# A change to a kernel

A Trainium2 kernel in Tile for eight cores. Each change is traced through the code before it is run; then its result is given, and at the end why.

## The inputs

From the reference program:

~~~python
kernel_name = 'mk_adaln_d2_jaxref_r8_f9ac0c'
~~~

The reference program's inputs, by name, type and shape, before any split over the cores:

~~~text
L0_attn_J: bfloat16 [4, 1024, 128]
L0_attn_W_Q: bfloat16 [128, 128]
L0_attn_W_K: bfloat16 [128, 128]
L0_attn_gamma: bfloat16 [128]
L0_attn_beta: bfloat16 [128]
L0_ffn_gate_w: bfloat16 [8, 128]
L0_ffn_gate_b: bfloat16 [8]
L0_ffn_w1: bfloat16 [8, 128, 512]
L0_ffn_b1: bfloat16 [8, 512]
L0_ffn_w2: bfloat16 [8, 512, 128]
L0_ffn_b2: bfloat16 [8, 128]
L0_c: bfloat16 [4, 128]
L0_wmod: bfloat16 [128, 768]
L1_attn_W_emb: bfloat16 [2048, 128]
L1_attn_W_anchor: bfloat16 [64, 64]
L1_attn_W_out: bfloat16 [128, 1024]
L1_attn_b_out: bfloat16 [128]
L1_ffn_w1_w: bfloat16 [512, 128]
L1_ffn_w1_s: bfloat16 [512]
L1_ffn_w2_w: bfloat16 [512, 128]
L1_ffn_w2_s: bfloat16 [512]
L1_ffn_h1_w: bfloat16 [512, 512]
L1_ffn_h1_s: bfloat16 [512]
L1_ffn_h2_w: bfloat16 [512, 512]
L1_ffn_h2_s: bfloat16 [512]
L1_ffn_w3_w: bfloat16 [128, 512]
L1_ffn_w3_s: bfloat16 [128]
L1_c: bfloat16 [4, 128]
L1_wmod: bfloat16 [128, 768]
~~~

## The kernel

This version passes the check below. Lines that stand in the diff are not repeated here, as marked.

~~~python
import math
from contextlib import ExitStack
import concourse.bass as bass
import concourse.tile as tile
from concourse import mybir
from concourse.libnrt import PhysicalAddress, get_dma_mask_from_physical, logical_to_physical_core_id
from concourse.masks import make_identity
F32 = mybir.dt.float32
BF16 = mybir.dt.bfloat16
ALU = mybir.AluOpType
ACTF = mybir.ActivationFunctionType
AX = mybir.AxisListType
EPS = 1e-5
GROUP = [list(range(8))]
DEL = 0.125
CST = 1.0 / (128.0 * DEL)
def input_shard_spec():
    ab = ("core_a", "core_b", "hbm")[:2]
    return {
        "L0_attn_J": (ab, None, None),
        "L0_c": (ab, None),
        "L1_c": (ab, None),
    }
def kernel(tc: tile.TileContext, ins: dict, outs: list) -> None:
    nc = tc.nc
    with ExitStack() as es:
        es.enter_context(nc.allow_low_precision("bf16 activations"))
        es.enter_context(nc.allow_non_contiguous_dma("small loads"))
        cp = es.enter_context(tc.tile_pool(name="const", bufs=1))
        wp = es.enter_context(tc.tile_pool(name="work", bufs=1))
        sp = es.enter_context(tc.tile_pool(name="small", bufs=2))
        rp = es.enter_context(tc.tile_pool(name="rot", bufs=3))
        front = ExitStack()
        pools = [front.enter_context(tc.tile_pool(name="psumf", bufs=1, space=bass.MemoryType.PSUM))]
        V, A, G, P = nc.vector, nc.scalar, nc.gpsimd, nc.tensor
        def pu():
            return pools[-1].tile([128, 1024], F32, name="pu", bufs=3)
        def py():
            return pools[-1].tile([128, 512], F32, name="py", bufs=8 if len(pools) == 1 else 2)
        def pyb():
            return pools[-1].tile([128, 1024], BF16, name="py", bufs=8 if len(pools) == 1 else 2)
        def sc_(a, b):
            return slice(a * b, a * b + b)
        J = ins["L0_attn_J"]
        crow = cp.tile([1, 2, 128], BF16, name="crow")
        wmod = [cp.tile([128, 768], BF16, name=f"wmod{l}") for l in range(2)]
        A.dma_start(out=crow[:, 0, :], in_=ins["L0_c"][:, :])
        A.dma_start(out=wmod[0][:], in_=ins["L0_wmod"][:, :])
        S_ = nc.sync
        half = S_.partition_id() % 2
        x0 = wp.tile([128, 8, 128], BF16, name="x0")
        for i in range(2):
            off = half * 512 if i == 0 else (1 - half) * 512
            S_.dma_start(out=x0[:, i * 4 : i * 4 + 4, :],
                         in_=J[0, bass.ds(off, 512), :].rearrange("(p t) d -> p t d", t=4))
        wq = cp.tile([128, 128], BF16, name="wq")
# ... lines 57 to 91 stand in the diff
        S_.dma_start(out=stageB[1:2, :], in_=row("L1_ffn_w3_s"))
        for i, k in enumerate(["w1_s", "w2_s", "h1_s", "h2_s"]):
            S_.dma_start(out=stageB[2 + 4 * i : 6 + 4 * i, :], in_=row("L1_ffn_" + k))
        fw = cp.tile([128, 2, 4, 128], BF16, name="fw")
        fh = cp.tile([128, 2, 4, 512], BF16, name="fh")
        fw3 = cp.tile([128, 512], BF16, name="fw3")
        for i, k in enumerate(["w1_w", "w2_w"]):
            S_.dma_start(out=fw[:, i, :, :], in_=ins["L1_ffn_" + k][:, :].rearrange("(c p) i -> p c i", p=128))
        for i, k in enumerate(["h1_w", "h2_w"]):
            S_.dma_start(out=fh[:, i, :, :], in_=ins["L1_ffn_" + k][:, :].rearrange("(c p) i -> p c i", p=128))
        S_.dma_start(out=fw3[:], in_=ins["L1_ffn_w3_w"][:, :])
        ones = cp.tile([128, 512], BF16, name="ones")
        V.memset(ones[:], 1.0)
        one11 = cp.tile([1, 1], BF16, name="one11")
        V.memset(one11[:], 1.0)
        warm = cp.tile([1, 1], F32, name="warm")
        A.activation(warm[:], one11[:], ACTF.Gelu)
        ident = cp.tile([128, 128], BF16, name="ident")
        make_identity(nc, ident[:])
        mhalf = cp.tile([128, 8], F32, name="mhalf")
# ... lines 112 to 127 stand in the diff
            for _ in range(n):
# ... lines 129 to 145 stand in the diff
                    P.matmul(cl[:, j : j + 1], lhsT=wmod[l][:, sc_(j, 128)], rhs=sc[:, s_ : s_ + 1],
# ... lines 147 to 172 stand in the diff
                self.st, self.mv, self.ve, self.rs, self.nb = (t_("st_", [T, 6]), t_("mv_", [T, 2]), t_("ve_", [T]),
# ... lines 174 to 189 stand in the diff
                V.tensor_scalar(out, self.src(t), self.mv[:, t, 0:1], self.rs[:, t : t + 1], ALU.subtract, ALU.mult)
# ... lines 191 to 211 stand in the diff
        A.copy(Mm[:], Mm_p[:, 0:128])
        Z_p = py()
# ... lines 214 to 241 stand in the diff
            P.transpose(hT_p[:, sc_(t, 128)], h0[:, t, :], ident[:])
# ... lines 243 to 285 stand in the diff
        gg0 = cp.tile([128, 128], F32, name="gg0")
        A.copy(gg0[:], rw_p[:, 0:128])
        gb0h = cp.tile([128, 128], BF16, name="gb0h")
        A.copy(gb0h[:], rw_p[:, 128:256])
        xf = py()
        P.matmul(xf[:], lhsT=ident[:], rhs=x0[:, 0:4, :].rearrange("p t d -> p (t d)"), start=True, stop=False)
        P.matmul(xf[:], lhsT=ones[:, 0:128], rhs=bt(dg0[:, 1, :], 4), start=False, stop=True)
        dga1 = cp.tile([128, 128], BF16, name="dga1")
        Wc0 = cp.tile([128, 1024], BF16, name="Wc0")
        Wc = cp.tile([128, 1024], BF16, name="Wc")
        woT = cp.tile([128, 8, 128], BF16, name="woT")
        U0 = cp.tile([128, 16, 128], BF16, name="U0")
        U = cp.tile([128, 16, 128], BF16, name="U")
        def prep_wab():
            wa_p = pyb()
            P.transpose(wa_p[0:64, 0:64], wanc[:], ident[0:64, 0:64])
            P.transpose(wa_p[64:128, 64:128], wanc[:], ident[0:64, 0:64])
            A.mul(wab[0:64, 0:64], wa_p[0:64, 0:64], 0.125)
            A.mul(wab[64:128, 64:128], wa_p[64:128, 64:128], 0.125)
        def prep_wc0(i):
            u = py()
            for k in range(4):
                P.matmul(u[:, sc_(k, 128)], lhsT=wemb[:, i * 4 + k, :], rhs=wab[:], start=True, stop=True)
            A.copy(Wc0[:, sc_(i, 512)], u[:])
        def prep_wc(i):
            u = py()
            P.matmul(u[:], lhsT=MTa1[:], rhs=Wc0[:, sc_(i, 512)], start=True, stop=True)
            A.copy(Wc[:, sc_(i, 512)], u[:])
        def prep_wo(i):
            u = py()
            for k in range(4):
                P.matmul(u[:, sc_(k, 128)], lhsT=wout[:, sc_(i * 4 + k, 128)], rhs=dga1[:], start=True, stop=True)
            A.copy(woT[:, sc_(i, 4), :].rearrange("p k o -> p (k o)"), u[:])
        def prep_u0(i, q):
            u = py()
            for k in range(4):
                h = i * 8 + k * 2 + q
                r = sc_(q, 64)
# ... lines 324 to 334 stand in the diff
        Lc = LN(4, "c", lambda t: x1[:, t, :])
        xn1 = wp.tile([128, 4, 128], BF16, name="xn1")
        h1T = wp.tile([128, 512], BF16, name="h1T")
        def center(t):
            V.scalar_tensor_tensor(an[:, t, :], in0=Lb.src(t), scalar=Lb.mv[:, t, 0:1], in1=gg0[:], op0=ALU.subtract,
                                   op1=ALU.mult)
# ... lines 341 to 393 stand in the diff
        gss = [None] * 8
# ... lines 395 to 411 stand in the diff
        top = sp.tile([128, 4, 8], F32, name="top")
        idx = sp.tile([128, 4, 8], mybir.dt.uint32, name="idx")
        for t in range(4):
            V.max(top[:, t, :], g[:, t, :])
        dd = sp.tile([128, 4], F32, name="dd")
        V.tensor_tensor(dd[:], top[:, :, 1], top[:, :, 0], ALU.subtract)
        ex = sp.tile([128, 4], F32, name="ex")
        G.tensor_tensor(ex[:], ebase[:], dd[:], ALU.pow)
        for e in range(2, 8):
            scale_w2(e)
        b2s = cp.tile([8, 128], BF16, name="b2s")
        V.tensor_tensor(b2s[:], b2[:], gb0h[0:8, :], ALU.mult)
        for t in range(4):
            V.max_index(idx[:, t, :], top[:, t, :], g[:, t, :])
        idf = sp.tile([128, 4, 8], F32, name="idf")
        V.tensor_copy(idf[:], idx[:])
        w01 = sp.tile([128, 4, 2], F32, name="w01")
        V.tensor_scalar(w01[:, :, 0], ex[:], 1.0, None, ALU.add)
        V.reciprocal(w01[:, :, 0], w01[:, :, 0])
        V.tensor_tensor(w01[:, :, 1], ex[:], w01[:, :, 0], ALU.mult)
        wt = wp.tile([128, 4, 8], F32, name="wt")
        wt2 = wp.tile([128, 4, 8], F32, name="wt2")
        for w_, j in ((wt, 0), (wt2, 1)):
            V.tensor_tensor(w_[:], iota8[:].unsqueeze(1).to_broadcast([128, 4, 8]),
                            idf[:, :, j : j + 1].to_broadcast([128, 4, 8]), ALU.is_equal)
            V.tensor_tensor(w_[:], w_[:], w01[:, :, j : j + 1].to_broadcast([128, 4, 8]), ALU.mult)
        V.tensor_tensor(wt[:], wt[:], wt2[:], ALU.add)
        wtb = wp.tile([128, 4, 8], BF16, name="wtb")
        V.tensor_copy(wtb[:], wt[:])
        x2 = wp.tile([128, 4, 128], F32, name="x2")
        Ld = LN(4, "d", lambda t: x2[:, t, :])
        def down_mm(e, y, ts):
            for t in ts:
                for c in range(4):
                    P.matmul(y[:, sc_(t, 128)], lhsT=gss[e][:, c, sc_(t, 128)], rhs=W2s[:, e * 4 + c, :],
                             start=(c == 0), stop=(c == 3))
        def down_acc(e, y, ts):
            for t in ts:
                V.scalar_tensor_tensor(x2[:, t, :], in0=y[:, sc_(t, 128)], scalar=wt[:, t, e : e + 1],
                                       in1=(x1 if e == 0 else x2)[:, t, :], op0=ALU.mult, op1=ALU.add)
        dgs = cp.tile([128, 17, 128], BF16, name="dgs")
        fwT = cp.tile([128, 2, 512], BF16, name="fwT")
        fhT = cp.tile([128, 2, 4, 512], BF16, name="fhT")
        fw3T = cp.tile([128, 4, 128], BF16, name="fw3T")
        bob = cp.tile([128, 128], BF16, name="bob")
        def prep_dgs():
            p = pyb()
            P.transpose(p[:, 0:18], stageB[:], ident[0:18, 0:18])
            colB = cp.tile([128, 19], F32, name="colB")
            V.tensor_copy(colB[:, 0:18], p[:, 0:18])
            V.tensor_tensor(colB[:, 18:19], colB[:, 1:2], g1[:, 1:2], ALU.mult)
            for i in range(17):
                G.tensor_scalar(dgs[:, i, :], ident[:], colB[:, 2 + i : 3 + i], None, ALU.mult)
            G.tensor_copy(bob[:], colB[:, 0:1].to_broadcast([128, 128]))
        def prep_fw():
            u = pu()
            for i in range(2):
                for c in range(4):
                    P.matmul(u[:, i * 512 + c * 128 : i * 512 + (c + 1) * 128], lhsT=fw[:, i, c, :],
                             rhs=dgs[:, i * 4 + c, :], start=True, stop=True)
            A.copy(fwT[:].rearrange("p a b -> p (a b)"), u[:])
        def prep_fh(l, i2):
            u = pu()
            for i in range(2):
                for c in range(4):
                    P.matmul(u[:, i * 512 + c * 128 : i * 512 + (c + 1) * 128], lhsT=fh[:, l, c, sc_(i2 * 2 + i, 128)],
                             rhs=dgs[:, 8 + l * 4 + c, :], start=True, stop=True)
            A.copy(fhT[:, l, i2 * 2 : i2 * 2 + 2, :].rearrange("p a b -> p (a b)"), u[:])
        def prep_fw3():
            u = pu()
            for i in range(4):
                P.matmul(u[:, sc_(i, 128)], lhsT=fw3[:, sc_(i, 128)], rhs=dgs[:, 16, :], start=True, stop=True)
            A.copy(fw3T[:].rearrange("p a b -> p (a b)"), u[:, 0:512])
        for e in range(7):
            y = py()
            down_mm(e, y, range(4))
            if e < 6:
                ups(e + 2)
            down_acc(e, y, range(4))
            if e == 0:
                wT_p = pyb()
                for t in range(4):
                    P.transpose(wT_p[0:8, sc_(t, 128)], wtb[:, t, :], ident[:])
                wT = wp.tile([8, 512], BF16, name="wT")
                V.tensor_copy(wT[:], wT_p[0:8, 0:512])
            if e == 1:
                bp = py()
                for t in range(4):
                    P.matmul(bp[:, sc_(t, 128)], lhsT=wT[:, sc_(t, 128)], rhs=b2s[:], start=True, stop=True)
                V.tensor_tensor(x2[:], x2[:], bp[:].rearrange("p (t d) -> p t d", t=4), ALU.add)
# ... lines 502 to 516 stand in the diff
        h2T = wp.tile([128, 4, 128], BF16, name="h2T")
# ... lines 518 to 524 stand in the diff
                P.transpose(p[:, sc_(t, 128)], h2[:, t, :], ident[:])
            A.copy(h2T[:, 2 * i : 2 * i + 2, :].rearrange("p a b -> p (a b)"), p[:, i * 256 : i * 256 + 256])
        Ls, nms, Es = [None] * 4, [None] * 4, [None] * 4
        def lg_mm(t):
            L = pu()
            Ls[t] = L
            for q in range(2):
                P.matmul(L[:, sc_(q, 512)], lhsT=h2T[:, t, :], rhs=Wc[:, sc_(q, 512)], start=True, stop=True)
        def lg_max(t):
# ... lines 534 to 546 stand in the diff
            A.activation(E[:].rearrange("p h a -> p (h a)"), Ls[t][:], ACTF.Exp)
        def norm(t):
            E = Es[t]
            z1 = sp.tile([128, 16, 32], BF16, name="z1")
            V.tensor_tensor(z1[:], E[:, :, 0:32], E[:, :, 32:64], ALU.add)
            Z = sp.tile([128, 16], F32, name="Z", bufs=4)
            V.tensor_reduce(Z[:], z1[:], AX.X, ALU.add)
            R = sp.tile([128, 16], F32, name="R", bufs=4)
            V.reciprocal(R[:], Z[:])
            (V if t == 3 else G).tensor_tensor(attn[:, t, :].rearrange("p (h a) -> p h a", a=64), E[:],
                                               R[:].unsqueeze(2).to_broadcast([128, 16, 64]), ALU.mult)
        def accum(t):
            for q in range(2):
                P.matmul(TT[:, sc_(q, 512)], lhsT=h2[:, t, :], rhs=attn[:, t, sc_(q, 512)], start=(t == 0), stop=(t == 3))
        def atrans(t):
            p = pyb()
            for k in range(8):
                P.transpose(p[:, sc_(k, 128)], attn[:, t, sc_(k, 128)], ident[:])
            A.copy(aT[:, t, :, :].rearrange("p k n -> p (k n)"), p[:])
        shape_h2(0)
        lg_mm(0)
        shape_h2(1)
# ... lines 569 to 582 stand in the diff
        TT = pu()
        accum(0)
        atrans(0)
        norm(2)
        accum(1)
        atrans(1)
        norm(3)
        accum(2)
        accum(3)
        order.close()
        order.enter_context(tc.manual_schedule(engines={ET.PE, ET.Activation, ET.DVE}))
        mineF = wp.tile([128, 512], F32, name="mineF")
        mine = mineF[:].bitcast(BF16)
        theirsF = wp.tile([128, 512], F32, name="theirsF")
        theirs = theirsF[:].bitcast(BF16)
        A.copy(mine[:, 0:512], TT[:, 0:512])
        V.tensor_copy(mine[:, 512:1024], TT[:, 512:1024])
        with tc.collective(replica_groups=GROUP, alternate_barrier_sems=True, shared_outs=[theirsF[:]], sems=1) as cc:
            for arm in tc.SwitchCoreId([mybir.EngineType.Pool], n=128):
                peer = PhysicalAddress.from_phys(logical_to_physical_core_id(arm.logical ^ 1, arm.node_id_4),
                                                 node_id=arm.node_id_4)
                cc.remote_dma(theirsF[:], mineF[:], remote_sem=cc.sems[0], pid=peer.pnc, routing_id=peer.rid,
                              dma_engine_mask=0xFFFF)
            cc.wait_inc(cc.sems[0], 16, acquire=[theirsF[:]])
        P_p = pu()
        S_p = py()
        def anchors(s_, src):
            for k in range(8):
                P.matmul(S_p[:, k : k + 1], lhsT=src[:, sc_(k, 128)], rhs=cst_c[:], start=(s_ == 0 and k == 0),
                         stop=(s_ == 1 and k == 7), skip_group_check=True)
            for k in range(8):
                for j in range(2):
                    P.matmul(P_p[64 * j : 64 * j + 64, sc_(k, 128)], lhsT=src[:, sc_(2 * k + j, 64)], rhs=U[:, 2 * k + j, :],
                             start=(s_ == 0 and k % 4 == 0), stop=(s_ == 1 and k % 4 == 3), skip_group_check=True)
# ... lines 617 to 633 stand in the diff
        h3T = wp.tile([128, 512], BF16, name="h3T")
        Le = LN(4, "e", lambda t: x3[:, t, :])
        for i in range(2):
            yp = py()
            for t in (2 * i, 2 * i + 1):
                P.matmul(yp[:, sc_(t, 128)], lhsT=bob[:], rhs=dga1[:], start=True, stop=False)
                for k in range(8):
# ... lines 641 to 647 stand in the diff
        f2 = wp.tile([128, 2, 4, 256], BF16, name="f2")
        f3 = wp.tile([128, 2, 4, 256], BF16, name="f3")
        fl = lambda ap: ap.rearrange("p c n -> p (c n)")
        sgs = [None, None]
        def ffn_norm(i):
            p = pyb()
            for t in (2 * i, 2 * i + 1):
                Le.plain(xn3[:, t, :], t)
                P.transpose(p[:, sc_(t, 128)], xn3[:, t, :], ident[:])
# ... lines 657 to 664 stand in the diff
            for c in range(4):
                P.matmul(b_p[:, sc_(c, 256)], lhsT=fwT[:, 1, sc_(c, 128)], rhs=h3T[:, sc_(i, 256)], start=True, stop=True)
            s_ = sp.tile([128, 1024], BF16, name="s_")
            A.activation(s_[:], a_p[:], ACTF.Silu)
# ... lines 669 to 681 stand in the diff
        outv = outs[0].rearrange("b n d -> (b n d)").rearrange("(r p f) -> p r f", r=8, p=128)
        def ffn_out(i, cc):
            o_p = py()
            for t in range(2):
                for c in range(4):
# ... lines 687 to 707 stand in the diff
        ffn_gate(0)
        ffn_in(1)
        ffn_gate(1)
        ffn_h(0, 0, f1, f2)
        ffn_h(1, 0, f1, f2)
        ffn_h(0, 1, f2, f3)
        ffn_h(1, 1, f2, f3)
        with tc.collective(replica_groups=GROUP, alternate_barrier_sems=True, shared_outs=[every[:]], sems=2) as cc:
            ffn_out(0, cc)
            ffn_out(1, cc)
        order.close()
~~~

## The check

Each version is built for the chip and then run in the instruction-level simulator with its race detector on. The run must end, and the outputs must be finite and agree with the reference within bounds. A version can fail by a data race, a semaphore race, a deadlock, NaN or inf, wrong values, a read of memory that it has not written, or a refusal by the build. The simulator fills memory that was never written with NaN and refuses most reads of bytes that still belong to an earlier tile. Tile gives a tile its slot at its first write; tiles of one tag take their slots in the order in which the code first writes them, while other ready work may be reordered; a deadlock over slots is found when the kernel is built.

## Change 1, to the kernel above

~~~diff
--- before.py
+++ after.py
@@ -57,35 +57,34 @@
         wk = cp.tile([128, 128], BF16, name="wk")
         S_.dma_start(out=wq[:], in_=ins["L0_attn_W_Q"][:, :])
         S_.dma_start(out=wk[:], in_=ins["L0_attn_W_K"][:, :])
-        b1r = cp.tile([1, 4096], BF16, name="b1r")
-        S_.dma_start(out=b1r[:], in_=ins["L0_ffn_b1"][:, :].rearrange("e h -> (e h)").rearrange("(o n) -> o n", o=1))
-        W1 = cp.tile([128, 8, 512], BF16, name="W1")
-        def load_w1(e):
-            S_.dma_start(out=W1[:, e : e + 4, :], in_=ins["L0_ffn_w1"][e : e + 4, :, :].rearrange("e d h -> d e h"))
-        load_w1(0)
-        stageA = cp.tile([10, 128], BF16, name="stageA")
+        stageA = cp.tile([42, 128], BF16, name="stageA")
         stageB = cp.tile([18, 128], BF16, name="stageB")
         row = lambda k: ins[k][:].rearrange("(c p) -> c p", p=128)
         S_.dma_start(out=stageA[0:1, :], in_=row("L0_attn_gamma"))
         S_.dma_start(out=stageA[1:2, :], in_=row("L0_attn_beta"))
+        S_.dma_start(out=crow[:, 1, :], in_=ins["L1_c"][:, :])
         S_.dma_start(out=stageA[2:10, :], in_=ins["L0_ffn_gate_w"][:, :])
-        load_w1(4)
-        S_.dma_start(out=crow[:, 1, :], in_=ins["L1_c"][:, :])
-        gbr = cp.tile([1, 8], BF16, name="gbr")
-        S_.dma_start(out=gbr[:], in_=ins["L0_ffn_gate_b"][:].rearrange("(o d) -> o d", o=1))
+        S_.dma_start(out=stageA[10:42, :], in_=ins["L0_ffn_b1"][:, :].rearrange("e (c p) -> (e c) p", p=128))
+        S_.dma_start(out=wmod[1][:], in_=ins["L1_wmod"][:, :])
         wanc = cp.tile([64, 64], BF16, name="wanc")
         S_.dma_start(out=wanc[:], in_=ins["L1_attn_W_anchor"][:, :])
-        S_.dma_start(out=wmod[1][:], in_=ins["L1_wmod"][:, :])
         wout = cp.tile([128, 1024], BF16, name="wout")
         S_.dma_start(out=wout[:], in_=ins["L1_attn_W_out"][:, :])
+        W1 = cp.tile([128, 8, 512], BF16, name="W1")
+        def load_w1(e):
+            S_.dma_start(out=W1[:, e : e + 4, :], in_=ins["L0_ffn_w1"][e : e + 4, :, :].rearrange("e d h -> d e h"))
         wemb = cp.tile([128, 16, 128], BF16, name="wemb")
         wembr = ins["L1_attn_W_emb"][:, :].rearrange("(k p) c -> p k c", p=128)
         S_.dma_start(out=wemb[:, 0:8, :], in_=wembr[:, 0:8, :])
+        load_w1(0)
         S_.dma_start(out=wemb[:, 8:16, :], in_=wembr[:, 8:16, :])
+        gbr = cp.tile([1, 8], BF16, name="gbr")
+        S_.dma_start(out=gbr[:], in_=ins["L0_ffn_gate_b"][:].rearrange("(o d) -> o d", o=1))
+        load_w1(4)
         W2 = cp.tile([128, 8, 4, 128], BF16, name="W2")
         for e in range(0, 8, 4):
-            S_.dma_start(out=W2[:, e : e + 4, :, :].rearrange("p e c d -> p e (c d)"),
-                         in_=ins["L0_ffn_w2"][e : e + 4, :, :].rearrange("e (p c) d -> p e (c d)", c=4))
+            S_.dma_start(out=W2[:, e : e + 4, :, :].rearrange("p e c d -> p (e c) d"),
+                         in_=ins["L0_ffn_w2"][e : e + 4, :, :].rearrange("e (c p) d -> p (e c) d", p=128))
         b2 = cp.tile([8, 128], BF16, name="b2")
         S_.dma_start(out=b2[:], in_=ins["L0_ffn_b2"][:, :])
         S_.dma_start(out=stageB[0:1, :], in_=row("L1_attn_b_out"))
@@ -112,16 +111,14 @@
         G.memset(mhalf[:], -0.5)
         ebase = cp.tile([128, 4], F32, name="ebase")
         G.memset(ebase[:], math.e)
-        cst_r = cp.tile([1, 128], BF16, name="cst_r")
-        V.memset(cst_r[:], CST)
         cst_c = cp.tile([128, 1], BF16, name="cst_c")
         V.memset(cst_c[:], CST)
         wab = cp.tile([128, 128], BF16, name="wab")
-        V.memset(wab[:], 0.0)
+        G.memset(wab[:], 0.0)
         iota8 = cp.tile([128, 8], F32, name="iota8")
         G.iota(iota8[:], pattern=[[1, 8]], base=0, channel_multiplier=0, allow_small_or_imprecise_dtypes=True)
         sel = cp.tile([16, 16, 64], BF16, name="sel")
-        V.memset(sel[:], 1.0)
+        G.memset(sel[:], 1.0)
         G.affine_select(out=sel[:], in_=sel[:], pattern=[[1, 16], [0, 64]], compare_op=ALU.is_equal, fill=0.0,
                         base=0, channel_multiplier=-1)
         def heat(ap, n):
@@ -129,17 +126,23 @@
                 P.matmul(ap, lhsT=ones[:, 0:128], rhs=ones[:], start=True, stop=True)
         def bt(ap, n):
             return ap.unsqueeze(1).to_broadcast([128, n, 128])
+        def run(*lists):
+            lists = [list(l) for l in lists]
+            while any(lists):
+                for l in lists:
+                    if l:
+                        l.pop(0)()
         def mods_pe(l):
             cl = py()
             P.matmul(cl[:, 6:7], lhsT=crow[:, l, :], rhs=one11[:], start=True, stop=True)
             th = sp.tile([128, 1], F32, name="th")
             A.activation(th[:], cl[:, 6:7], ACTF.Tanh, scale=0.5)
             scf = sp.tile([128, 1], F32, name="scf")
-            V.scalar_tensor_tensor(scf[:], in0=th[:], scalar=1.0, in1=cl[:, 6:7], op0=ALU.add, op1=ALU.mult)
             sc = sp.tile([128, 2], BF16, name="sc")
-            V.tensor_copy(sc[:, 0:1], scf[:])
-            V.tensor_tensor(sc[:, 1:2], scf[:], sc[:, 0:1], ALU.subtract)
-            return cl, sc
+            ops = [lambda: V.scalar_tensor_tensor(scf[:], in0=th[:], scalar=1.0, in1=cl[:, 6:7], op0=ALU.add, op1=ALU.mult),
+                   lambda: V.tensor_copy(sc[:, 0:1], scf[:]),
+                   lambda: V.tensor_tensor(sc[:, 1:2], scf[:], sc[:, 0:1], ALU.subtract)]
+            return cl, sc, ops
         def mods_mm(l, cl, sc):
             for j in range(6):
                 for s_ in range(2):
@@ -147,26 +150,25 @@
                              start=(s_ == 0), stop=(s_ == 1))
         def mods_cols(l, cl):
             mc = cp.tile([128, 6], F32, name=f"mc{l}")
-            V.tensor_scalar(mc[:], cl[:, 0:6], 0.5, None, ALU.mult)
             D = cp.tile([128, 2], F32, name=f"D{l}")
-            V.tensor_scalar(D[:], mc[:, 1::3], 1.0, None, ALU.add)
-            o = cp.tile([128, 2], F32, name=f"o{l}")
-            V.scalar_tensor_tensor(o[:], in0=D[:], scalar=-DEL, in1=mc[:, 0::3], op0=ALU.mult, op1=ALU.add)
-            V.tensor_scalar(o[:], o[:], CST, None, ALU.mult)
-            return mc, D, o
-        def shiftT(D, o, j, name):
-            m = cp.tile([128, 128], BF16, name=name)
-            V.tensor_scalar(m[:], ident[:], D[:, j : j + 1], o[:, j : j + 1], ALU.mult, ALU.add)
-            return m
+            o = cp.tile([128, 1], F32, name=f"o{l}")
+            m = cp.tile([128, 128], BF16, name=f"MTa{l}")
+            ops = [lambda: V.tensor_scalar(mc[:], cl[:, 0:6], 0.5, None, ALU.mult),
+                   lambda: V.tensor_scalar(D[:], mc[:, 1::3], 1.0, None, ALU.add),
+                   lambda: V.scalar_tensor_tensor(o[:], in0=D[:, 0:1], scalar=-DEL, in1=mc[:, 0:1], op0=ALU.mult,
+                                                  op1=ALU.add),
+                   lambda: V.tensor_scalar(o[:], o[:], CST, None, ALU.mult),
+                   lambda: V.tensor_scalar(m[:], ident[:], D[:, 0:1], o[:], ALU.mult, ALU.add)]
+            return mc, D, m, ops
         def clampg(mc, l):
             src = mc[:, 2::3]
             sg = sp.tile([128, 2], F32, name="sg")
-            V.tensor_scalar(sg[:], src, 0.0, 2.0, ALU.is_ge, ALU.mult)
-            V.tensor_scalar(sg[:], sg[:], -1.0, None, ALU.add)
             g = cp.tile([128, 2], F32, name=f"g{l}")
-            V.tensor_tensor(g[:], src, sg[:], ALU.mult)
-            V.scalar_tensor_tensor(g[:], in0=g[:], scalar=0.25, in1=sg[:], op0=ALU.max, op1=ALU.mult)
-            return g
+            ops = [lambda: V.tensor_scalar(sg[:], src, 0.0, 2.0, ALU.is_ge, ALU.mult),
+                   lambda: V.tensor_scalar(sg[:], sg[:], -1.0, None, ALU.add),
+                   lambda: V.tensor_tensor(g[:], src, sg[:], ALU.mult),
+                   lambda: V.scalar_tensor_tensor(g[:], in0=g[:], scalar=0.25, in1=sg[:], op0=ALU.max, op1=ALU.mult)]
+            return g, ops
         class LN:
             def __init__(self, T, name, src):
                 t_ = lambda n, w: sp.tile([128] + w, F32, name=n + name, bufs=1)
@@ -174,16 +176,16 @@
                                                                t_("rs_", [T]), t_("nb_", [T]))
                 self.src = src
             def stats(self, a, b):
-                for t in range(a, b):
-                    V.bn_stats(self.st[:, t, :], self.src(t))
-                for t in range(a, b):
-                    V.bn_aggr(self.mv[:, t, :], self.st[:, t, :])
-                V.tensor_scalar(self.ve[:, a:b], self.mv[:, a:b, 1], EPS, None, ALU.add)
-                G.tensor_tensor(self.rs[:, a:b], self.ve[:, a:b], mhalf[:, 0 : b - a], ALU.pow)
+                bn = lambda t: lambda: V.bn_stats(self.st[:, t, :], self.src(t))
+                ag = lambda t: lambda: V.bn_aggr(self.mv[:, t, :], self.st[:, t, :])
+                def fin():
+                    V.tensor_scalar(self.ve[:, a:b], self.mv[:, a:b, 1], EPS, None, ALU.add)
+                    G.tensor_tensor(self.rs[:, a:b], self.ve[:, a:b], mhalf[:, 0 : b - a], ALU.pow)
+                return [bn(t) for t in range(a, b)] + [ag(t) for t in range(a, b)] + [fin]
             def shift(self, a, b):
-                V.scalar_tensor_tensor(self.nb[:, a:b], in0=self.mv[:, a:b, 0], scalar=-1.0, in1=self.rs[:, a:b],
-                                       op0=ALU.mult, op1=ALU.mult)
-                V.tensor_scalar(self.nb[:, a:b], self.nb[:, a:b], DEL, None, ALU.add)
+                return [lambda: V.scalar_tensor_tensor(self.nb[:, a:b], in0=self.mv[:, a:b, 0], scalar=-1.0,
+                                                       in1=self.rs[:, a:b], op0=ALU.mult, op1=ALU.mult),
+                        lambda: V.tensor_scalar(self.nb[:, a:b], self.nb[:, a:b], DEL, None, ALU.add)]
             def shifted(self, out, t):
                 V.tensor_scalar(out, self.src(t), self.rs[:, t : t + 1], self.nb[:, t : t + 1], ALU.mult, ALU.add)
             def plain(self, out, t):
@@ -191,21 +193,17 @@
         ET = mybir.EngineType
         order = ExitStack()
         order.enter_context(tc.manual_schedule(engines={ET.PE, ET.Activation, ET.DVE, ET.Pool}))
-        hp = py()
-        heat(hp[:], 4)
-        cl0, sc0 = mods_pe(0)
-        heat(hp[:], 3)
-        mods_mm(0, cl0, sc0)
+        cl0, sc0, ops = mods_pe(0)
         L0 = LN(8, "a", lambda t: x0[:, t, :])
-        L0.stats(0, 2)
-        mc0, D0, o0 = mods_cols(0, cl0)
-        MTa0 = shiftT(D0, o0, 0, "MTa0")
         BT_p = py()
         P.matmul(BT_p[:, 0:128], lhsT=wk[:], rhs=wq[:], start=True, stop=True)
         BT = wp.tile([128, 128], BF16, name="BT")
         A.copy(BT[:], BT_p[:, 0:128])
-        L0.stats(2, 4)
-        MTb0 = shiftT(D0, o0, 1, "MTb0")
+        run(ops, L0.stats(0, 2))
+        mods_mm(0, cl0, sc0)
+        mc0, D0, MTa0, ops = mods_cols(0, cl0)
+        g0, ops2 = clampg(mc0, 0)
+        run(L0.stats(2, 4), ops)
         Mm_p = pyb()
         P.transpose(Mm_p[:, 0:128], MTa0[:], ident[:])
         Mm = wp.tile([128, 128], BF16, name="Mm")
@@ -214,28 +212,14 @@
         P.matmul(Z_p[:, 0:128], lhsT=BT[:], rhs=MTa0[:], start=True, stop=True)
         Z2 = wp.tile([128, 128], BF16, name="Z2")
         A.copy(Z2[:], Z_p[:, 0:128])
-        heat(hp[:], 4)
         X_p = py()
         P.matmul(X_p[:, 0:128], lhsT=MTa0[:], rhs=Z2[:], start=True, stop=True)
         X = wp.tile([128, 128], BF16, name="X")
         A.mul(X[:], X_p[:, 0:128], 1.0 / math.sqrt(128.0))
         h0 = wp.tile([128, 8, 128], BF16, name="h0")
-        L0.stats(4, 6)
-        L0.shift(0, 2)
-        for t in range(2):
-            L0.shifted(h0[:, t, :], t)
-        L0.stats(6, 8)
-        L0.shift(2, 4)
-        for t in range(2, 4):
-            L0.shifted(h0[:, t, :], t)
-        g0 = clampg(mc0, 0)
-        W1p = cp.tile([128, 8, 4, 128], BF16, name="W1p")
-        def prep_w1(e):
-            u = py()
-            P.matmul(u[:], lhsT=MTb0[:], rhs=W1[:, e, :], start=True, stop=False)
-            P.matmul(u[:], lhsT=cst_r[:], rhs=b1r[:, sc_(e, 512)], start=False, stop=True)
-            A.copy(W1p[:, e, :, :].rearrange("d c p -> d p c"), u[:].rearrange("d (p c) -> d p c", c=4))
-        prep_w1(0)
+        hs = lambda a, b: [lambda t=t: L0.shifted(h0[:, t, :], t) for t in range(a, b)]
+        run(L0.stats(4, 6), L0.shift(0, 2) + hs(0, 2))
+        run(L0.stats(6, 8), L0.shift(2, 4) + hs(2, 4))
         hT_p = pyb()
         G_p = py()
         for t in range(4):
@@ -243,43 +227,45 @@
             P.matmul(G_p[:, 0:128], lhsT=h0[:, t, :], rhs=h0[:, t, :], start=(t == 0), stop=False)
         h0T = wp.tile([128, 512], BF16, name="h0T")
         A.copy(h0T[:], hT_p[:, 0:512])
-        L0.shift(4, 6)
+        run(L0.shift(4, 6) + hs(4, 6), ops2)
+        cl1, sc1, ops = mods_pe(1)
+        run(L0.shift(6, 8) + hs(6, 8), ops)
         for t in range(4, 6):
-            L0.shifted(h0[:, t, :], t)
-        L0.shift(6, 8)
-        L0.shifted(h0[:, 6, :], 6)
-        A.activation(h0[:, 7, :], x0[:, 7, :], ACTF.Identity, scale=L0.rs[:, 7:8], bias=L0.nb[:, 7:8])
-        prep_w1(1)
+            P.matmul(G_p[:, 0:128], lhsT=h0[:, t, :], rhs=h0[:, t, :], start=False, stop=False)
         HX_p = py()
         P.matmul(HX_p[:], lhsT=X[:], rhs=h0T[:], start=True, stop=True)
         HXT = wp.tile([128, 512], BF16, name="HXT")
         A.copy(HXT[:], HX_p[:])
+        stT_p = pyb()
+        P.transpose(stT_p[:, 0:42], stageA[:], ident[0:42, 0:42])
+        cols = cp.tile([128, 42], F32, name="cols")
+        A.copy(cols[:], stT_p[:, 0:42])
+        gwT = cp.tile([128, 8], BF16, name="gwT")
+        A.copy(gwT[:], stT_p[:, 2:10])
+        for t in range(6, 8):
+            P.matmul(G_p[:, 0:128], lhsT=h0[:, t, :], rhs=h0[:, t, :], start=False, stop=(t == 7))
         Jn = py()
         for t in range(4):
             P.matmul(Jn[:, sc_(t, 128)], lhsT=h0T[:, sc_(t, 128)], rhs=Mm[:], start=(t == 0), stop=False,
                      skip_group_check=True)
-        for t in range(4, 8):
-            P.matmul(G_p[:, 0:128], lhsT=h0[:, t, :], rhs=h0[:, t, :], start=False, stop=(t == 7))
-        stT_p = pyb()
-        P.transpose(stT_p[:, 0:10], stageA[:], ident[0:10, 0:10])
-        cols = cp.tile([128, 10], F32, name="cols")
-        A.copy(cols[:], stT_p[:, 0:10])
         Gs = wp.tile([128, 128], BF16, name="Gs")
         V.tensor_copy(Gs[:], G_p[:, 0:128])
         GM_p = py()
         P.matmul(GM_p[:, 0:128], lhsT=Gs[:], rhs=Mm[:], start=True, stop=True)
+        mods_mm(1, cl1, sc1)
         gc = sp.tile([128, 2], F32, name="gc")
         V.tensor_scalar(gc[:], cols[:, 0:2], g0[:, 0:1], None, ALU.mult)
         dg0 = cp.tile([128, 3, 128], BF16, name="dg0")
-        V.tensor_scalar(dg0[:, 0, :], ident[:], gc[:, 0:1], None, ALU.mult)
+        V.tensor_scalar(dg0[:, 2, :], ident[:], g0[:, 1:2], None, ALU.mult)
         GM = wp.tile([128, 128], BF16, name="GM")
         V.tensor_copy(GM[:], GM_p[:, 0:128])
-        prep_w1(2)
         for t in range(4):
             P.matmul(Jn[:, sc_(t, 128)], lhsT=HXT[:, sc_(t, 128)], rhs=GM[:], start=False, stop=(t == 3),
                      skip_group_check=True)
+        V.tensor_scalar(dg0[:, 0, :], ident[:], gc[:, 0:1], None, ALU.mult)
         V.tensor_scalar(dg0[:, 1, :], ident[:], gc[:, 1:2], None, ALU.mult)
-        V.tensor_scalar(dg0[:, 2, :], ident[:], g0[:, 1:2], None, ALU.mult)
+        mc1, D1, MTa1, ops = mods_cols(1, cl1)
+        ops.pop(0)()
         rw_p = py()
         P.matmul(rw_p[:, 0:128], lhsT=ones[:, 0:128], rhs=dg0[:, 0, :], start=True, stop=True)
         P.matmul(rw_p[:, 128:256], lhsT=ones[:, 0:128], rhs=dg0[:, 2, :], start=True, stop=True)
@@ -324,11 +310,9 @@
                 P.matmul(u[:, sc_(k, 128)], lhsT=wemb[r, 8 + h // 2, :], rhs=woT[r, h // 2, :], start=True, stop=True)
             A.copy(U0[:, i * 8 + q : i * 8 + q + 7 : 2, :], u[:].rearrange("p (k o) -> p k o", k=4))
         def prep_u(i):
-            u = pu()
-            for k in range(2):
-                P.matmul(u[:, sc_(k, 512)], lhsT=MTa1[:], rhs=U0[:, sc_(i * 2 + k, 4), :].rearrange("p k o -> p (k o)"),
-                         start=True, stop=True)
-            V.tensor_copy(U[:, sc_(i, 8), :].rearrange("p k o -> p (k o)"), u[:])
+            u = py()
+            P.matmul(u[:], lhsT=MTa1[:], rhs=U0[:, sc_(i, 4), :].rearrange("p k o -> p (k o)"), start=True, stop=True)
+            V.tensor_copy(U[:, sc_(i, 4), :].rearrange("p k o -> p (k o)"), u[:])
         Lb = LN(4, "b", lambda t: Jn[:, sc_(t, 128)])
         an = wp.tile([128, 4, 128], F32, name="an")
         x1 = wp.tile([128, 4, 128], F32, name="x1")
@@ -341,53 +325,33 @@
         def resid(t):
             V.scalar_tensor_tensor(x1[:, t, :], in0=an[:, t, :], scalar=Lb.rs[:, t : t + 1], in1=xf[:, sc_(t, 128)],
                                    op0=ALU.mult, op1=ALU.add)
-        prep_w1(3)
-        Lb.stats(0, 2)
-        cl1, sc1 = mods_pe(1)
-        Lb.stats(2, 4)
-        prep_w1(4)
-        mods_mm(1, cl1, sc1)
+        prep_wab()
+        g1, ops2 = clampg(mc1, 1)
+        run(Lb.stats(0, 2), ops)
+        run(Lb.stats(2, 4), ops2)
+        prep_wc0(0)
+        prep_wc0(1)
         center(0)
         center(1)
         resid(0)
         resid(1)
-        prep_w1(5)
-        Lc.stats(0, 2)
-        mc1, D1, o1 = mods_cols(1, cl1)
-        center(2)
-        center(3)
-        resid(2)
-        resid(3)
-        Lc.stats(2, 4)
-        g1 = clampg(mc1, 1)
         V.tensor_scalar(dga1[:], ident[:], g1[:, 0:1], None, ALU.mult)
-        MTa1 = shiftT(D1, o1, 0, "MTa1")
-        prep_w1(6)
-        prep_w1(7)
-        prep_wab()
-        gwT = cp.tile([128, 8], BF16, name="gwT")
-        A.copy(gwT[:], cols[:, 2:10])
-        gwp_p = py()
-        P.matmul(gwp_p[:, 0:8], lhsT=MTb0[:], rhs=gwT[:], start=True, stop=False)
-        P.matmul(gwp_p[:, 0:8], lhsT=cst_r[:], rhs=gbr[:], start=False, stop=True)
-        gwp = cp.tile([128, 8], BF16, name="gwp")
-        A.copy(gwp[:], gwp_p[:, 0:8])
         prep_wo(0)
         prep_wo(1)
-        prep_wc0(0)
-        prep_wc0(1)
+        cr = lambda a, b: [lambda t=t: center(t) for t in range(a, b)] + [lambda t=t: resid(t) for t in range(a, b)]
+        run(Lc.stats(0, 2), cr(2, 4))
+        run(Lc.stats(2, 4))
+        prep_u0(0, 0)
+        prep_u0(0, 1)
+        prep_wc(0)
+        prep_wc(1)
         for i in range(2):
             p = pyb()
             for t in (2 * i, 2 * i + 1):
                 Lc.plain(xn1[:, t, :], t)
                 P.transpose(p[:, sc_(t % 2, 128)], xn1[:, t, :], ident[:])
-            V.tensor_scalar(h1T[:, sc_(i, 256)], p[:, 0:256], DEL, None, ALU.add)
-        for i in range(2):
-            prep_wc(i)
-            for q in range(2):
-                prep_u0(i, q)
-        front.close()
-        pools.append(es.enter_context(tc.tile_pool(name="psum", bufs=1, space=bass.MemoryType.PSUM)))
+            V.tensor_scalar(h1T[:, sc_(i, 256)], p[:, 0:256], D0[:, 1:2], mc0[:, 3:4], ALU.mult, ALU.add)
+            prep_u0(1, i)
         W2s = cp.tile([128, 32, 128], BF16, name="W2s")
         def scale_w2(e):
             G.tensor_tensor(W2s[:, sc_(e, 4), :], W2[:, e, :, :], bt(gb0h[:], 4), ALU.mult)
@@ -395,17 +359,17 @@
         def ups(e):
             gs = rp.tile([128, 4, 512], BF16, name="gs")
             gss[e] = gs
-            for c2 in range(2):
-                u = pu()
-                for k in range(2):
-                    P.matmul(u[:, sc_(k, 512)], lhsT=W1p[:, e, c2 * 2 + k, :], rhs=h1T[:], start=True, stop=True)
-                A.activation(gs[:, c2 * 2 : c2 * 2 + 2, :].rearrange("p a b -> p (a b)"), u[:], ACTF.Gelu)
+            for c in range(4):
+                u = py()
+                P.matmul(u[:], lhsT=W1[:, e, sc_(c, 128)], rhs=h1T[:], start=True, stop=True)
+                A.activation(gs[:, c, :], u[:], ACTF.Gelu, bias=cols[:, 10 + e * 4 + c : 11 + e * 4 + c])
         ups(0)
         scale_w2(0)
         scale_w2(1)
         g_p = py()
         for t in range(4):
-            P.matmul(g_p[:, sc_(t, 8)], lhsT=h1T[:, sc_(t, 128)], rhs=gwp[:], start=True, stop=True)
+            P.matmul(g_p[:, sc_(t, 8)], lhsT=h1T[:, sc_(t, 128)], rhs=gwT[:], start=True, stop=False)
+            P.matmul(g_p[:, sc_(t, 8)], lhsT=ones[0:1, 0:128], rhs=gbr[:], start=False, stop=True)
         ups(1)
         g = sp.tile([128, 4, 8], F32, name="g")
         V.tensor_copy(g[:], g_p[:, 0:32].rearrange("p (t e) -> p t e", t=4))
@@ -502,15 +466,18 @@
             if e == 2:
                 prep_dgs()
             if e in (3, 4):
-                prep_u(e - 3)
+                prep_u(2 * e - 6)
+                prep_u(2 * e - 5)
         A.activation(warm[:], one11[:], ACTF.Exp)
         ya, yb = py(), py()
         down_mm(7, ya, (0, 1))
         down_mm(7, yb, (2, 3))
         down_acc(7, ya, (0, 1))
-        Ld.stats(0, 2)
+        run(Ld.stats(0, 2))
         down_acc(7, yb, (2, 3))
-        Ld.stats(2, 4)
+        run(Ld.stats(2, 4))
+        front.close()
+        pools.append(es.enter_context(tc.tile_pool(name="psum", bufs=1, space=bass.MemoryType.PSUM)))
         prep_fw()
         prep_fh(0, 0)
         h2 = wp.tile([128, 4, 128], BF16, name="h2")
@@ -518,7 +485,7 @@
         attn = wp.tile([128, 4, 1024], BF16, name="attn")
         aT = wp.tile([128, 4, 8, 128], BF16, name="aT")
         def shape_h2(i):
-            Ld.shift(2 * i, 2 * i + 2)
+            run(Ld.shift(2 * i, 2 * i + 2))
             p = pyb()
             for t in (2 * i, 2 * i + 1):
                 Ld.shifted(h2[:, t, :], t)
@@ -534,13 +501,16 @@
             nm = sp.tile([128, 16], BF16, name="nm", bufs=4)
             nms[t] = nm
             V.tensor_reduce(nm[:], Ls[t][:].rearrange("p (h a) -> p h a", a=64), AX.X, ALU.max, negate=True)
-        def lg_exp(t):
+        nmTs = [None] * 4
+        def lg_tr(t):
             p = pyb()
             P.transpose(p[0:16, 0:128], nms[t][:], ident[:])
-            nmT = sp.tile([16, 128], BF16, name="nmT")
+            nmT = sp.tile([16, 128], BF16, name="nmT", bufs=4)
+            nmTs[t] = nmT
             A.copy(nmT[:], p[0:16, 0:128])
+        def lg_exp(t):
             for q in range(2):
-                P.matmul(Ls[t][:, sc_(q, 512)], lhsT=nmT[:], rhs=sel[:, sc_(q, 8), :].rearrange("p h a -> p (h a)"),
+                P.matmul(Ls[t][:, sc_(q, 512)], lhsT=nmTs[t][:], rhs=sel[:, sc_(q, 8), :].rearrange("p h a -> p (h a)"),
                          start=False, stop=True, skip_group_check=True)
             E = sp.tile([128, 16, 64], BF16, name="E", bufs=4)
             Es[t] = E
@@ -569,14 +539,18 @@
         lg_max(0)
         lg_mm(1)
         lg_mm(2)
+        lg_tr(0)
+        lg_max(1)
+        lg_tr(1)
         lg_exp(0)
-        lg_max(1)
+        lg_max(2)
+        lg_tr(2)
         lg_exp(1)
-        lg_max(2)
+        norm(0)
         lg_mm(3)
+        lg_max(3)
         lg_exp(2)
-        norm(0)
-        lg_max(3)
+        lg_tr(3)
         lg_exp(3)
         norm(1)
         prep_fw3()
@@ -617,17 +591,17 @@
         atrans(2)
         anchors(0, mine)
         atrans(3)
-        prep_fh(0, 1)
         anchors(1, theirs)
         S = wp.tile([128, 8], F32, name="S")
         V.tensor_scalar(S[:], S_p[:, 0:8], 1e-30, None, ALU.max)
         Ri = wp.tile([128, 8], F32, name="Ri")
         V.reciprocal(Ri[:], S[:])
         Pm = wp.tile([128, 8, 128], BF16, name="Pm")
-        V.tensor_tensor(Pm[:, 0:4, :], P_p[:, 0:512].rearrange("p (k o) -> p k o", k=4),
-                        Ri[:, 0:4].unsqueeze(2).to_broadcast([128, 4, 128]), ALU.mult)
-        for k in range(4, 8):
+        V.tensor_tensor(Pm[:, 0:5, :], P_p[:, 0:640].rearrange("p (k o) -> p k o", k=5),
+                        Ri[:, 0:5].unsqueeze(2).to_broadcast([128, 5, 128]), ALU.mult)
+        for k in range(5, 8):
             A.mul(Pm[:, k, :], P_p[:, sc_(k, 128)], Ri[:, k : k + 1])
+        prep_fh(0, 1)
         prep_fh(1, 0)
         x3 = wp.tile([128, 4, 128], F32, name="x3")
         xn3 = wp.tile([128, 4, 128], BF16, name="xn3")
@@ -641,7 +615,7 @@
                     P.matmul(yp[:, sc_(t, 128)], lhsT=aT[:, t, k, :], rhs=Pm[:, k, :], start=False, stop=(k == 7))
             V.tensor_tensor(x3[:, 2 * i : 2 * i + 2, :], x2[:, 2 * i : 2 * i + 2, :],
                             yp[:, sc_(i, 256)].rearrange("p (t d) -> p t d", t=2), ALU.add)
-            Le.stats(2 * i, 2 * i + 2)
+            run(Le.stats(2 * i, 2 * i + 2))
         prep_fh(1, 1)
         A.activation(warm[:], one11[:], ACTF.Silu)
         f1 = wp.tile([128, 2, 4, 256], BF16, name="f1")
@@ -657,8 +631,6 @@
             V.tensor_scalar(h3T[:, sc_(i, 256)], p[:, sc_(i, 256)], D1[:, 1:2], mc1[:, 3:4], ALU.mult, ALU.add)
         def ffn_in(i):
             a_p = pu()
-            if i == 0:
-                heat(a_p[:, 0:512], 3)
             for c in range(4):
                 P.matmul(a_p[:, sc_(c, 256)], lhsT=fwT[:, 0, sc_(c, 128)], rhs=h3T[:, sc_(i, 256)], start=True, stop=True)
             b_p = pu()
@@ -669,13 +641,15 @@
             sgs[i] = (b_p, s_)
         def ffn_gate(i):
             b_p, s_ = sgs[i]
-            V.tensor_tensor(fl(f1[:, i, :, :]), b_p[:], s_[:], ALU.mult)
+            for q in range(2):
+                V.tensor_tensor(fl(f1[:, i, 2 * q : 2 * q + 2, :]), b_p[:, sc_(q, 512)], s_[:, sc_(q, 512)], ALU.mult)
         def ffn_h(i, l, src, dst):
             u = pu()
-            for c in range(4):
-                for k in range(4):
-                    P.matmul(u[:, sc_(c, 256)], lhsT=fhT[:, l, k, sc_(c, 128)], rhs=src[:, i, k, :], start=(k == 0),
-                             stop=(k == 3))
+            for kk in range(2):
+                for c in range(4):
+                    for k in (2 * kk, 2 * kk + 1):
+                        P.matmul(u[:, sc_(c, 256)], lhsT=fhT[:, l, k, sc_(c, 128)], rhs=src[:, i, k, :],
+                                 start=(k == 0 and c % 2 == 0), stop=(k == 3 and c % 2 == 1), skip_group_check=True)
             A.activation(fl(dst[:, i, :, :]), u[:], ACTF.Gelu)
         x4 = wp.tile([128, 2, 256], BF16, name="x4")
         every = W1
@@ -687,21 +661,21 @@
                     P.matmul(o_p[:, sc_(t, 128)], lhsT=f3[:, i, c, sc_(t, 128)], rhs=fw3T[:, c, :], start=(c == 0),
                              stop=(c == 3))
             V.tensor_tensor(x4[:, i, :], x3[:, 2 * i : 2 * i + 2, :].rearrange("p t d -> p (t d)"), o_p[:, 0:256], ALU.add)
-            nc.sync.dma_start(out=outv[:, 0, sc_(i, 256)], in_=x4[:, i, :])
-            for arm in tc.SwitchCoreId([mybir.EngineType.Pool], n=128):
+            for arm in tc.SwitchCoreId([ET.Pool, ET.SP], n=128):
                 rank = arm.logical % 8
                 root = arm.logical - rank
                 phys = [logical_to_physical_core_id(root + r, arm.node_id_4) for r in range(8)]
+                masks = [get_dma_mask_from_physical(phys[r], phys[0]) for r in range(8)]
                 if rank:
                     dst = PhysicalAddress.from_phys(phys[0], node_id=arm.node_id_4)
                     cc.remote_dma(every[:, rank, sc_(i, 256)], x4[:, i, :], remote_sem=cc.sems[i], pid=dst.pnc,
-                                  routing_id=dst.rid, dma_engine_mask=get_dma_mask_from_physical(phys[rank], phys[0]))
+                                  routing_id=dst.rid, dma_engine_mask=masks[rank])
                 else:
                     if i == 0:
                         cc.wait_entry_barrier(synchronizes=[])
-                    inc = sum(bin(get_dma_mask_from_physical(phys[r], phys[0])).count("1") for r in range(1, 8))
-                    cc.wait_inc(cc.sems[i], inc, acquire=[every[:, :, sc_(i, 256)]])
-            nc.sync.dma_start(out=outv[:, 1:8, sc_(i, 256)], in_=every[:, 1:8, sc_(i, 256)])
+                    cc.wait_inc(cc.sems[i], sum(bin(m).count("1") for m in masks[1:]), acquire=[every[:, :, sc_(i, 256)]])
+                    nc.sync.dma_start(out=outv[:, 0, sc_(i, 256)], in_=x4[:, i, :])
+                    nc.sync.dma_start(out=outv[:, 1:8, sc_(i, 256)], in_=every[:, 1:8, sc_(i, 256)])
         ffn_norm(0)
         ffn_in(0)
         ffn_norm(1)
~~~

### Trace

1. Hunks in order.
- Loads: `b1r` dropped; `stageA` grows to 42 rows, with b1 in rows 10 to 41; `W2` reordered to `(c p)`; SP load order changed.
- Constants: `cst_r` dropped; `wab` and `sel` memsets move to Pool; `run` added.
- `mods_pe`, `mods_cols`, `clampg`, `LN.stats` and `LN.shift` return lists of closures; `shiftT` and MTb are gone.
- Front part: `heat`/`hp` and `W1p`/`prep_w1` removed; tag `py` draws reordered; `gwT` taken from `stT_p`.
- `prep_u` and `ups` draw `py`; `front.close()` moves after `Ld.stats`.
- Softmax: `lg_exp` split into `lg_tr` and `lg_exp`; `nmT` gets 4 buffers.
- `Pm` split 5/3; `prep_fh(0, 1)` moved; `ffn_gate` halved; `ffn_h` loops reordered.
- Output: stores move into the rank-0 arm, over Pool and SP.

2. Is a closure list ever made and not run, or run too late? `mods_pe(0)` ops run with `L0.stats(0, 2)`, before `mods_mm(0, ...)` reads `sc`. `mods_cols(0)` ops run before the transpose of `MTa0`. `clampg(mc0)` is `ops2`, run with `hs(4, 6)`, before `gc` reads `g0`. `mods_pe(1)` ops run with `hs(6, 8)`, before `mods_mm(1, ...)`. `mods_cols(1)`: `ops.pop(0)()` writes `mc1`, and the other four run with `Lb.stats(0, 2)`; the first reader of `MTa1` is `prep_wc(0)`, later. `g1` is complete before `dga1`. `Ld` and `Le` calls are wrapped in `run`. Loop variables are bound by `t=t` or by the factories `bn(t)`, `ag(t)`. Every list runs before its reader.

3. Does interleaving put a reader before its writer? `run(L0.stats(4,6), L0.shift(0,2) + hs(0,2))`: `nb[0:2]` needs `rs[0:2]`, whose `fin` ran earlier. `run(Lc.stats(0,2), cr(2,4))` emits bn0, center2, bn1, center3, ag0, resid2, ag1, resid3, fin. bn0 and bn1 need `x1[0]` and `x1[1]`, from `resid(0)` and `resid(1)` before it; resid2 needs `Lb.rs[2]`, from `Lb.stats(2,4)`. Closed.

4. Is the expert algebra still right? `D` takes `mc[:, 1::3]`, columns 1 and 4, plus 1; hence `D0[:, 1:2]` is one plus the second scale, and `mc0[:, 3:4]` the second shift. `h1T` is therefore fully modulated and needs no DEL trick. Hidden unit c*128+p comes from `W1[:, e, sc_(c, 128)]`. Its bias row is 10+4e+c: e=0,c=0 gives 10, e=3,c=2 gives 24, e=7,c=3 gives 41, slice 41:42 of 42. `W2[p, e, c, d]` is w2[e, c*128+p, d]. The `(e c)` merge holds, since four c strides of 128*128 make one e stride of 512*128. The gate adds `ones[0:1, 0:128]` times `gbr`, a K=1 matmul giving gbr exactly. Each t starts its group after the previous one ended, so the bank-wide clearing of bits harms nothing. Values agree.

5. Do front PSUM tiles fit? Tag `py` has 8 slots of 2 KiB, all 8 banks; any `pu` drawn in front would need 6 more. Draws before `front.close()`: `prep_u` uses `py()`, `ups` uses `py()`, `prep_dgs` uses `pyb()`; `prep_fw` and `prep_fh` follow the append. No `pu` occurs in front.

6. Can the 8 slots deadlock? First writes run cl0, BT_p, Mm_p, Z_p, X_p, hT_p, G_p, cl1, HX_p, stT_p, Jn, GM_p, rw_p, xf. cl0 ends at `mc0`, before Mm_p is written. At Jn the tiles whose last access lies ahead are G_p, cl1 and Jn; at xf they are Jn and xf, plus `rw_p` pending two ACT copies. All are freed by earlier instructions in program order. Jn ends at `center(3)` and xf at `resid(3)`, before the `ups` flow. In that flow, e=0 holds y0 and four `u`, freed by the Gelu on ACT, while `down_acc(0)` waits only for y0, `x1` and `wt`. `g_p` is read by V after `ups(1)` is emitted, with one plus four slots taken. Nothing waits on a later instruction.

7. The `gs` rotation has 3 slots: at e=0, `ups(2)` takes the third; at e=1, `ups(3)` takes gs0's slot, last read by `down_mm(0)`; at e=5, `ups(7)` takes gs4's, read just before. Closed by those reads.

8. `prep_u(2 * e - 6)` gives 0 and 1 at e=3, 2 and 3 at e=4; `U[:, sc_(i, 4), :]` covers 0 to 15. `U0` is filled by `prep_u0(0,0)`, `(0,1)`, `(1,0)` and `(1,1)`, the last two in the h1T loop. Complete.

9. After the append there are 3 `pu` and 2 `py`, 8 banks. Up to P_p the `pu` order is fw, fh00, L0, L1, L2, L3, fw3, TT, P_p. L3 needs L0's slot, freed by the exp in `lg_exp(0)`, emitted before `lg_mm(3)`. fw3 follows exp 1, TT follows exp 2. `lg_tr(1)` waits for `lg_max(1)`, emitted first; its `p` is freed by an immediate ACT copy. Each `nmT` has its own buffer. S_p holds one `py` while `atrans(3)` uses the other. No cycle.

10. `Pm[:, 0:5]` reads P_p columns 0 to 639, so V enters bank 1 while ACT reads columns 640 up in the same bank. The Trainium skill's PSUM page makes two readers on one bank and quadrant a collision. Is it ordered? Both are accesses to one tile, and Tile serializes two engines on one bank within a tensor, so the cost is time only.

11. `ffn_h`: c=0 and 1 lie in bank 0, c=2 and 3 in bank 1. With c=0,k=0 the start clears bank 0. c=1,k=0 has no start; its bits are clear, so it overwrites, as the same page states for a matmul without `first_mm`. For kk=1 every matmul accumulates, c=3,k=3 last. No second start falls in a bank. `ffn_gate` halves q=0 and q=1 cover chunks 0-1 and 2-3. Correct.

12. Pool memsets: `wab` is SBUF and its diagonal blocks are written later by ACT; `sel` is memset then selected on the same partitions. Both operands are legal for GpSimd. The 42-column transpose has an even count and an identity of matching size.

13. `every = W1` is now read until `ups(7)`. Could a peer overwrite it early? The buffer is declared in `shared_outs=[every[:]]`, and `ups(7)` feeds `x2`, the first exchange and everything after, far ahead of the last collective; rank 0 also keeps `wait_entry_barrier`. Early overwriting finds no support in the lines.

14. Output arms: rank 0 does `wait_inc(..., acquire=[every[:, :, sc_(i, 256)]])`, then SP stores `x4` and slots 1 to 7. SP is in `SwitchCoreId([ET.Pool, ET.SP], n=128)`, so the DMA has its arm, and Tile orders it after the acquire. Other ranks no longer store. Before, their `every` held w1 weights rather than results, so their outputs could not have matched; only rank 0's can be what is compared. `masks` newly calls the mask helper with `phys[0]` twice; `masks[1:]` discards that value, but whether the helper accepts it is not shown. The sum still covers ranks 1 to 7.

15. Weighing: no printed line yields a fault. The riskiest new access is the SP store inside the rank-0 arm, closed by `acquire=[every[:, :, sc_(i, 256)]]`; next is the shared bank 1 of P_p, closed by Tile's bank tracking. What remains open is builder behaviour with DMA in an arm and the self-mask call. The forecast is that the version passes.

Verdict before the run: it passes the check (chance of passing: 77 in 100).

### Result

The version passed the check.

## Why change 1 passed

A near version read memory that it had not written, or went out of bounds:

~~~text
concourse.bass_interp.WorkerFailure: Worker process crashed during simulation: 1 (exit code 1), 2 (exit code 1), 3 (exit code 1), 4 (exit code 1), 5 (exit code 1), 6 (exit code 1), 7 (exit code 1), 8 (exit code 1)
Worker 1 raised RuntimeError: Attempt to read data for sbuf tensor sc_193 (id: 36) accessed memory that's uninitialized
(The other workers' errors are in this exception's `raised`, and on stderr.)
~~~

From that version to this one:

~~~diff
--- before.py
+++ after.py
@@ -195,5 +195,4 @@
         order.enter_context(tc.manual_schedule(engines={ET.PE, ET.Activation, ET.DVE, ET.Pool}))
         cl0, sc0, ops = mods_pe(0)
-        mods_mm(0, cl0, sc0)
         L0 = LN(8, "a", lambda t: x0[:, t, :])
         BT_p = py()
@@ -202,4 +201,5 @@
         A.copy(BT[:], BT_p[:, 0:128])
         run(ops, L0.stats(0, 2))
+        mods_mm(0, cl0, sc0)
         mc0, D0, MTa0, ops = mods_cols(0, cl0)
         g0, ops2 = clampg(mc0, 0)
~~~

The change turns the Vector work of `mods_pe` into closures: `return cl, sc, ops` hands back `sc` before any instruction has written it. The writers, `V.tensor_copy(sc[:, 0:1], scf[:])` and the subtraction into `sc[:, 1:2]`, are traced only when `run` pops them. The easiest break is therefore a consumer of `sc` placed ahead of `run`.

In the passing version `run(ops, L0.stats(0, 2))` stands before `mods_mm(0, cl0, sc0)`, so the matmuls with `rhs=sc[:, s_ : s_ + 1]` follow both writers in program order and Tile makes PE wait for Vector.

The near version differs only in having `mods_mm(0, cl0, sc0)` directly after `mods_pe(0)`. Its message says that a read of "sbuf tensor sc_193" touched memory "that's uninitialized". That is the name given to `sc`, and the only moved call is layer 0's `mods_mm`, whose matmuls read `sc` before `run` has popped its writers; layer 1's call still follows its own `run`. With no earlier write in the trace, Tile has no read-after-write edge to make; the later writes can only be ordered after the read.

The deciding rule comes from the code plus the language's dependency tracking: a closure orders nothing until called. For layer 1 the same protection is `run(L0.shift(6, 8) + hs(6, 8), ops)` before `mods_mm(1, cl1, sc1)`.

On a chip. No chip run of this version is shown, and a pass in the simulator leaves that open.

The trace in hindsight. The forecast was right. One sentence is too wide: step 14 has Tile order the arm's DMA "after the acquire", and step 15 leans on the same. `cc.wait_inc` only declares the coming count, so the store from `every` waits for it, while the store from `x4` reads no acquired buffer and for its data needs only the write of `x4`; that does no harm. Step 2 decided it: "`mods_pe(0)` ops run with `L0.stats(0, 2)`, before `mods_mm(0, ...)` reads `sc`", the very order the near version reverses. Step 15 ranks the SP store first and leaves this read out of its ranking.

Recounted and holding: b1 row 24 for e=3, c=2; four remaining `mods_cols(1)` closures; the `py` first-write order; the `pu` slots; P_p columns 0 to 639.

The pass settles, for this check only, the two doubts left open in steps 14 and 15: the DMA inside an arm and the `phys[0]`, `phys[0]` mask call. Those two had rested on builder behaviour that is not printed.

To carry over. When emitted instructions are turned into closures that a helper returns, find for each returned tile the call that runs its writer and check that it precedes every reader, since Tile orders a read only after writes already traced.
